# A change to a kernel

A Trainium2 kernel in raw Bass. Each change is traced through the code before it is run; then its result is given, and at the end why.

## The inputs

From the reference program:

~~~python
kernel_name = 'mk_gnn_resnorm_d1_gnn_r8_3a8f78'
_drawn_inputs = setup_inputs
def setup_inputs(seed: int=0):
    np.random.seed(seed)
    _w = jnp.asarray
    def _rec_inputs():
        import jax
        import jax.numpy as jnp
        _gk = jax.random.key(seed)
        x = -8.776e-05 + 1 * jax.random.normal(jax.random.fold_in(_gk, 1), (6250, 256), jnp.float32)
        _s = jax.random.randint(jax.random.fold_in(_gk, 2), (100000,), 0, 6250, jnp.int32)
        _d = jax.random.randint(jax.random.fold_in(_gk, 3), (100000,), 0, 6250, jnp.int32)
        _loop = jnp.arange(6250, dtype=jnp.int32)
        src = jnp.concatenate([_s, _d, _loop])
        dst = jnp.concatenate([_d, _s, _loop])
        _o = jnp.argsort(dst, stable=True)
        src = src[_o]
        dst = dst[_o]
        edge_type_16 = jax.random.randint(jax.random.fold_in(_gk, 12), (206250,), 0, 16, jnp.int32)
        edge_weight1 = jax.random.uniform(jax.random.fold_in(_gk, 13), (206250, 1), jnp.float32, 0.0, 0.999998)
        return (x, src, dst, edge_type_16, edge_weight1)
    x, src, dst, edge_type_16, edge_weight1 = _rec_inputs()
    def _L0_gnn_setup():
        import jax, jax.numpy as jnp
        import numpy as np
        N_NODES = 2500
        N_EDGES = 40000
        NUM_RELS = 16
        IN_FEAT = 256
        OUT_FEAT = 256
        key = jax.random.key(seed)
        k_h, k_w, k_n, k_s, k_d, k_r = jax.random.split(key, 6)
        h = jax.random.normal(k_h, (N_NODES, IN_FEAT), dtype=jnp.float32)
        weight = jax.random.normal(k_w, (NUM_RELS, IN_FEAT, OUT_FEAT), dtype=jnp.float32)
        norm = jax.random.uniform(k_n, (N_EDGES, 1), dtype=jnp.float32)
        src = jax.random.randint(k_s, (N_EDGES,), 0, N_NODES, dtype=jnp.int32)
        dst = jax.random.randint(k_d, (N_EDGES,), 0, N_NODES, dtype=jnp.int32)
        rel_type = jax.random.randint(k_r, (N_EDGES,), 0, NUM_RELS, dtype=jnp.int32)
        return {'h': h, 'weight': weight, 'norm': norm, 'src': src, 'dst': dst, 'rel_type': rel_type}
    _L0_gnn_all = _L0_gnn_setup()
    _L0_gnn_in = {k: v for k, v in _L0_gnn_all.items() if k in ('weight',)}
    del _L0_gnn_all
    return {'x': x, 'src': src, 'dst': dst, 'edge_type_16': edge_type_16, 'edge_weight1': edge_weight1, 'L0_gnn_weight': _L0_gnn_in['weight']}
def setup_inputs(seed=0):
    import zlib
    import numpy as np
    out = dict(_drawn_inputs(seed))
    spreads = {}
    factors = {}
    for name, (base, spread) in spreads.items():
        noise = np.random.default_rng([zlib.crc32(name.encode()), seed]).standard_normal(out[name].shape)
        drawn = base * np.exp(spread * noise) if base else spread * noise
        out[name] = jnp.asarray(drawn.astype(out[name].dtype))
    for name, factor in factors.items():
        out[name] = (out[name] * factor).astype(out[name].dtype)
    return out
~~~

## The kernel

This version passes the check below. Parts that the changes do not touch are left out, as marked.

~~~python
from contextlib import ExitStack
from math import ceil, sqrt
import concourse.bass as bass
from concourse import mybir
ALU = mybir.AluOpType
ACT = mybir.ActivationFunctionType
AX_X = mybir.AxisListType.X
F32 = mybir.dt.float32
F32R = mybir.dt.float32r
I32 = mybir.dt.int32
P = 128
EPS = 1e-5
SB = 128
UNIT = 4
SPREAD = 3.9
def windows(nodes, edges):
    degree = edges / nodes
    sigma = sqrt(degree)
    tiles = ceil((degree * SB + SPREAD * sigma * sqrt(SB)) / P)
    spans = []
    for b in range(0, SB, UNIT):
        first = degree * b - SPREAD * sigma * sqrt(b)
# ... lines 23 to 25 left out
    for t in range(tiles):
        units = [b for b, (first, last) in enumerate(spans) if first <= t <= last]
        found.append((UNIT * units[0], UNIT * (units[-1] + 1)))
    return found
def build(nc, x, src, dst, rel, norm, weight, out):
    N, F = x.shape
    E = src.shape[0]
    R = weight.shape[0]
    KH = F // P
    NB = ceil(N / SB)
    LAST = N - (NB - 1) * SB
    WIN = windows(N, E)
    CT = len(WIN)
    CE = CT * P
    WMAX = max(end - first for first, end in WIN) * R
    GN = 512 // R
    GROUPS = SB // GN
    OPEN = 2
    RING = 10
    BATCH = 7
    SROW = 330
    SROWS = E // SROW
    SP_ = 125
    SC = SROWS // SP_
    TAIL = 2 * CE
    PAD_DST = 1 << 19
    assert NB % 2 == 1 and 2 * CT % RING == 0 and CT % BATCH == 0 and GROUPS % OPEN == 0
    assert SROWS * SROW == E and SP_ * SC == SROWS and NB <= P and TAIL <= E
    group_tiles = []
    for g in range(GROUPS):
        hit = [t for t, (first, end) in enumerate(WIN) if first < (g + 1) * GN and end > g * GN]
        group_tiles.append((hit[0], hit[-1]))
    EVAC_LAG = 5
    PREPARE = (1, 2, 4, 6, 8, 12)
    PREPARE_0 = tuple(t + 19 for t in PREPARE)
    SEEK_ROW, SEEK_GATHER, SEEK_EDGE, SEEK_TURN, SEEK_TABLE = 2, 5, 10, 11, 13
    OPTIONAL = (CT - 2, CT - 1)
    CONFIRM = 3
    PRODUCT_FROM = 4
    NORM_AT = 10
    products_after = []
    done_products = 0
    for t in range(CT):
        upto = 0 if t < PRODUCT_FROM else ceil(KH * R * (t - PRODUCT_FROM + 1) / (CT - PRODUCT_FROM))
        products_after.append(upto - done_products)
        done_products = upto
    ET = 125
    NT = E // ET
    NR = 125
    NN = N // NR
    assert NT * ET == E and NN * NR == N and KH * P == F and ET <= P
    acc = nc.dram_tensor("acc", [N, F], F32, kind="Internal").ap()
    tail = nc.dram_tensor("tail", [4, TAIL + CE], I32, kind="Internal").ap()
    norm_i = norm.rearrange("e a -> (e a)").bitcast(I32)
    with ExitStack() as ctx:
        def sb(name, shape, dt=F32):
            return ctx.enter_context(nc.sbuf_tensor(name, shape, dt))
        def sem(name):
            return ctx.enter_context(nc.semaphore(name))
        w_sb = sb("w_sb", [P, R, KH, F])
        ident = sb("ident", [P, P])
        earlier = sb("earlier", [P, P])
        rel_iota = sb("rel_iota", [P, R])
        eps_col = sb("eps_col", [P, 1])
        ones = sb("ones", [P, 1])
        bound_row = sb("bound_row", [P, NB])
        bound_col = sb("bound_col", [P, 1])
        sample_i = sb("sample_i", [P, SC], I32)
        sample = sb("sample", [P, SC])
        below = sb("below", [P, SC, NB])
        hit_row = sb("hit_row", [P, 1])
# ... lines 97 to 105 left out
        rawf = sb("rawf", [CT, 3, P])
        meta = sb("meta", [P, 2, 4, CT])
        idx = sb("idx", [P, 2, CT], I32)
        key_a = sb("key_a", [P, CT])
        key = sb("key", [P, 2, CT])
        key_in = sb("key_in", [P, CT])
        key_hit = sb("key_hit", [P, CT])
        late_hits = sb("late_hits", [1, 2, len(OPTIONAL)], I32)
        hits = sb("hits", [P, 1])
        total = sb("total", [P, 1])
        win_base = sb("win_base", [P, CT])
        win_width = sb("win_width", [P, CT])
        block_base = sb("block_base", [P, NB + 1])
        col_iota = sb("col_iota", [P, WMAX])
        rows = sb("rows", [P, CT, F])
        hi = sb("hi", [P, RING, F], F32R)
        lo = sb("lo", [P, RING, F], F32R)
        onehot = sb("onehot", [P, RING, WMAX], F32R)
        a_sb = sb("a_sb", [P, 2, KH, R, SB])
        xr = sb("xr", [P, F])
        z = sb("z", [P, F])
        z_stat = sb("z_stat", [P, 6])
        z_mv = sb("z_mv", [P, 2])
        z_std = sb("z_std", [P, 1])
        z_rstd = sb("z_rstd", [P, 1])
        z_out = sb("z_out", [P, F])
        flag_f = sb("flag_f", [1, 1])
        flag_i = sb("flag_i", [1, 1], I32)
        g_src = sb("g_src", [P, 1], I32)
        g_dst = sb("g_dst", [P, 1], I32)
        g_rel = sb("g_rel", [P, 1], I32)
        g_norm = sb("g_norm", [P, 1])
        g_dstf = sb("g_dstf", [P, 1])
        g_relf = sb("g_relf", [P, 1])
        g_dstw = sb("g_dstw", [P, P])
        g_rows = sb("g_rows", [P, F])
        g_cur = sb("g_cur", [P, F])
        g_msg = sb("g_msg", [P, F])
        g_msgT = sb("g_msgT", [P, KH, P])
        g_mask = sb("g_mask", [P, R])
        g_y = sb("g_y", [P, F])
# ... lines 147 to 156 left out
        ps_a = ctx.enter_context(nc.psum_tensor("ps_a", [P, OPEN, KH, GN * R], F32))
        ps_m = ctx.enter_context(nc.psum_tensor("ps_m", [P, 512], F32))
        ps_f = ctx.enter_context(nc.psum_tensor("ps_f", [P, 512], F32))
        ps_z = ctx.enter_context(nc.psum_tensor("ps_z", [P, 2, 512], F32))
        ps_t = ps_m[:, 0:KH * P].rearrange("p (k e) -> p k e", k=KH)
        ps_d = ps_z[:, 1, 0:P]
        ps_r = ps_a[:, :, 0, :]
        ps_s = ps_z[:, 0, 0:F]
        s_w = sem("s_w")
        s_const = sem("s_const")
        s_acc = sem("s_acc")
# ... lines 168 to 204 left out
        s_hi = sem("s_hi")
        s_lo = sem("s_lo")
        s_tile = sem("s_tile")
        s_evac = sem("s_evac")
        s_prod = sem("s_prod")
        s_xr = sem("s_xr")
# ... lines 211 to 216 left out
        s_flag = sem("s_flag")
        s_total = sem("s_total")
        s_totalt = sem("s_totalt")
        s_go = sem("s_go")
        s_k = sem("s_k")
        s_base = sem("s_base")
        s_width = sem("s_width")
        s_ones = sem("s_ones")
        s_late = sem("s_late")
        s_late_hits = sem("s_late_hits")
        s_hitsum = sem("s_hitsum")
        s_rows = [sem(f"s_rows{t}") for t in range(CT)]
        block = ctx.enter_context(nc.Block())
        G = slice(0, ET)
        def at(b, per, more):
            u, k = b
            return k * per + more if u is None else u * (2 * per) + (k * per + more)
        def wait(eng, s, b, per, more):
            if b[0] is None and at(b, per, more) <= 0:
                return
            eng.wait_ge(s, at(b, per, more))
        def blocks(eng, one):
            one((None, 0), True, False, False)
            one((None, 1), True, True, False)
            one((None, 2), True, True, True)
            with eng.Fori(1, (NB - 1) // 2) as u:
                one((u, 1), True, True, True)
                one((u, 2), True, True, True)
            one((None, NB), False, True, True)
            one((None, NB + 1), False, False, True)
        def ring_slot(b, t):
            return (b[1] * CT + t) % RING
        def fast_sync(sp):
            def load_edges(b, first, arrays):
                if isinstance(b, int):
                    if b > 0:
                        sp.wait_ge(s_split, b)
                        sp.wait_ge(s_rawt, b)
                for a, v in enumerate(arrays):
                    sp.dma_start(raw[:, a, :], v[bass.ds(first, CE)].rearrange("(j p) -> j p", p=P)).then_inc(s_raw, 16)
            edges = (src, dst, rel, norm_i)
            tails = [tail[a, :] for a in range(4)]
            load_edges(0, 0, edges)
            sp.dma_start(sample_i[0:SP_, :], dst.rearrange("(p c e) -> p c e", c=SC, e=SROW)[:, :, 0],
                         allow_slow_non_contiguous=True).then_inc(s_sample, 16)
            sp.dma_start(xr[:, :], x[0:SB, :]).then_inc(s_xr, 16)
            sp.wait_ge(s_table, 1)
            load_edges(1, sp.value_load(first_i[0:1, 1:2], min_val=0, max_val=E - CE), edges)
            sp.dma_start(w_sb[:, :, :, :], weight.rearrange("r (k p) n -> p r k n", p=P)).then_inc(s_w, 16)
            for a, v in enumerate(edges):
                sp.dma_start(tail[a, 0:TAIL].rearrange("(p e) -> p e", p=64),
                             v[E - TAIL:E].rearrange("(p e) -> p e", p=64)).then_inc(s_tail, 16)
            sp.wait_ge(s_padset, 2)
            for a in range(4):
                sp.dma_start(tail[a, TAIL:TAIL + CE].rearrange("(p e) -> p e", p=64),
                             pad_i[:, int(a == 1), :]).then_inc(s_tail, 16)
            load_edges(2, sp.value_load(first_i[0:1, 2:3], min_val=0, max_val=E - CE), edges)
            with sp.Fori(1, NB - 3) as b:
                sp.wait_ge(s_split, b + 2)
                sp.wait_ge(s_rawt, b + 2)
                sp.sem_inc(s_tick, 1)
                load_edges(None, sp.value_load(first_i[0:1, bass.ds(b + 2, 1)], min_val=0, max_val=E - CE), edges)
                sp.wait_ge(s_z, b)
                sp.sem_inc(s_tick, 1)
                sp.dma_start(out[bass.ds(b * SB - SB, SB), :], z_out[:, :]).then_inc(s_out, 16)
                sp.dma_start(xr[:, :], x[bass.ds(b * SB, SB), :]).then_inc(s_xr, 16)
            for b in range(NB - 3, NB):
                if b == NB - 3:
                    sp.wait_ge(s_tail, 8 * 16)
                    load_edges(NB - 1, sp.value_load(first_i[0:1, NB - 1:NB], min_val=0, max_val=TAIL), tails)
                if b == NB - 2:
                    load_edges(NB, TAIL, tails)
                sp.wait_ge(s_z, b)
                rows_of = min(SB, N - b * SB)
                sp.dma_start(out[(b - 1) * SB:b * SB, :], z_out[:, :]).then_inc(s_out, 16)
                sp.dma_start(xr[0:rows_of, :], x[b * SB:b * SB + rows_of, :]).then_inc(s_xr, 16)
            sp.wait_ge(s_z, NB)
            sp.dma_start(out[(NB - 1) * SB:N, :], z_out[0:LAST, :]).then_inc(s_out, 16)
            sp.wait_ge(s_out, NB * 16)
        def fast_pool(pool):
            pool.memset(ident[:, :], 0.0).then_inc(s_const, 1)
            pool.iota(bound_row[:, :], [[SB, NB]], base=0, channel_multiplier=0,
                      allow_small_or_imprecise_dtypes=True).then_inc(s_const, 1)
            pool.iota(bound_col[:, :], [[0, 1]], base=0, channel_multiplier=SB,
                      allow_small_or_imprecise_dtypes=True).then_inc(s_const, 1)
            pool.wait_ge(s_const, 3)
            pool.affine_select(out=ident[:, :], in_=ident[:, :], compare_op=ALU.not_equal, fill=1.0,
                               base=0, pattern=[[-1, P]], channel_multiplier=1).then_inc(s_const, 1)
            pool.memset(pad_i[:, 0, :], 0).then_inc(s_padset, 1)
            pool.memset(pad_i[:, 1, :], PAD_DST).then_inc(s_padset, 1)
            pool.iota(block_base[:, :], [[SB * R, NB + 1]], base=0, channel_multiplier=0,
                      allow_small_or_imprecise_dtypes=True).then_inc(s_const, 1)
            pool.iota(col_iota[:, :], [[1, WMAX]], base=0, channel_multiplier=0,
                      allow_small_or_imprecise_dtypes=True).then_inc(s_const, 1)
            for width, t0, t1 in runs([(end - first) * R for first, end in WIN]):
                pool.memset(win_width[:, t0:t1], float(width)).then_inc(s_width, 1)
            gathered = [pool.alloc_register(f"gathered{t}") for t in OPTIONAL]
            last_row = pool.to_reg(N - 1)
            def gather(b, t):
                pool.indirect_dma_start(rows[:, t, :], None, x,
                                        bass.IndirectOffsetOnAxis(ap=idx[:, b[1] % 2, t:t + 1], axis=0),
                                        bounds_check=last_row, oob_is_err=False).then_inc(s_rows[t], 16)
            def confirm():
                for t, count in zip(OPTIONAL, gathered):
                    pool.wait_ge(s_rows[t], count)
                pool.sem_inc(s_late, 1)
            def gather_block(b, sums, products, rows_):
                if not sums:
                    return
                for t in range(CT):
                    if t == 0:
                        wait(pool, s_keys, b, 1, 1)
                    if t % BATCH == 0:
                        wait(pool, s_lo, b, 2 * CT, 2 * (t + BATCH - CT))
                        pool.sem_inc(s_tick, 1)
                    if t == CONFIRM and not (b[0] is None and b[1] == 0):
                        confirm()
                    if b[0] is None and b[1] == 0:
                        if t == SEEK_GATHER:
                            pool.wait_ge(s_hitrow, 1)
                            pool.indirect_dma_start(hit_dst[0:NB, :], None, dst.rearrange("(r e) -> r e", e=SROW),
                                                    bass.IndirectOffsetOnAxis(ap=hit_row_i[0:NB, :], axis=0),
                                                    bounds_check=SROWS - 1, oob_is_err=False).then_inc(s_hit, 16)
                        gather(b, t)
                        if t in OPTIONAL:
# ... lines 342 to 355 left out
        def fast_vector(dve):
            nf = [0]
            def done(ins):
                ins.then_inc(s_f, 1)
                nf[0] += 1
                dve.wait_ge(s_f, nf[0])
            def seek_samples():
                dve.wait_ge(s_sample, 16)
                done(dve.tensor_copy(sample[0:SP_, :], sample_i[0:SP_, :]))
                for c in range(SC):
                    dve.tensor_scalar(below[0:SP_, c, :], bound_row[0:SP_, :], sample[0:SP_, c:c + 1], None,
                                      ALU.is_gt).then_inc(s_seek, 1)
            B = slice(0, NB)
            def seek_row():
                dve.wait_ge(s_seekt, 1)
                done(dve.tensor_scalar(hit_row[B, :], ps_f[B, 0:1], -1.0, 0.0, ALU.add, ALU.max))
                dve.tensor_copy(hit_row_i[B, :], hit_row[B, :]).then_inc(s_hitrow, 1)
            def seek_edge():
                dve.wait_ge(s_hit, 16)
                done(dve.tensor_scalar(hit_cmp[B, :], hit_dst[B, :], bound_col[B, :], None, ALU.is_lt))
                done(dve.reduce_sum(hit_cnt[B, :], hit_cmp[B, :], axis=AX_X))
                dve.scalar_tensor_tensor(out=first_edge[B, :], in0=hit_row[B, :], scalar=float(SROW),
                                         in1=hit_cnt[B, :], op0=ALU.mult, op1=ALU.add).then_inc(s_first, 1)
            def seek_table():
                dve.wait_ge(s_firstt, 1)
                done(dve.tensor_scalar(first_row[0:1, 0:NB - 1], ps_f[0:1, 64:64 + NB - 1], float(E - CE), None,
                                       ALU.min))
                done(dve.tensor_scalar(first_row[0:1, NB - 1:NB], ps_f[0:1, 64 + NB - 1:64 + NB],
                                       float(-(E - TAIL)), 0.0, ALU.add, ALU.max))
                dve.tensor_copy(first_i[0:1, :], first_row[0:1, :]).then_inc(s_table, 1)
            def split_edges(b):
                wait(dve, s_raw, b, 64, 64)
                wait(dve, s_rawt, b, 1, 0)
                dve.tensor_copy(rawf[:, :, :], raw[:, 0:3, :]).then_inc(s_split, 1)
            def keys(b):
                k = b[1] % 2
                wait(dve, s_meta_f, b, 1, 1)
                m = meta[:, k, :, :]
                dve.tensor_copy(idx[:, k, :], m[:, 0, :]).then_inc(s_k, 1)
                dve.scalar_tensor_tensor(out=key_a[:, :], in0=m[:, 1, :], scalar=float(R), in1=m[:, 2, :],
# ... lines 396 to 398 left out
                dve.scalar_tensor_tensor(out=key[:, k, :], in0=key_a[:, :], scalar=base, in1=win_base[:, :],
                                         op0=ALU.subtract, op1=ALU.subtract).then_inc(s_k, 1)
                wait(dve, s_k, b, 6, 3)
                dve.sem_inc(s_keys, 1)
# ... lines 403 to 411 left out
            def convert_hits(b):
                wait(dve, s_hitsum, b, 1, 0)
                dve.tensor_copy(late_hits[0:1, b[1] % 2, :], ps_f[0:1, 300:300 + len(OPTIONAL)]).then_inc(s_late_hits, 1)
            def normalise(b):
                wait(dve, s_prod, b, 1, -1)
                wait(dve, s_xr, b, 16, -16)
                dve.tensor_tensor(z[:, :], xr[:, :], ps_z[:, b[1] % 2, 0:F], ALU.add).then_inc(s_zadd, 1)
                wait(dve, s_zadd, b, 1, -1)
                dve.bn_stats(z_stat[:, :], z[:, :]).then_inc(s_zvar, 1)
                wait(dve, s_zvar, b, 2, -3)
                dve.sem_inc(s_tick, 1)
                dve.bn_aggr(z_mv[:, :], z_stat[:, :]).then_inc(s_zvar, 1)
                wait(dve, s_zstd, b, 1, -1)
                dve.reciprocal(z_rstd[:, :], z_std[:, :]).then_inc(s_go, 1)
                wait(dve, s_go, b, 1, -1)
                wait(dve, s_out, b, 16, -32)
                dve.tensor_scalar(z_out[:, :], z[:, :], z_mv[:, 0:1], z_rstd[:, :],
                                  ALU.subtract, ALU.mult).then_inc(s_z, 1)
            def tile_block(b, sums, products, rows_):
                for t in range(CT):
                    if sums:
                        slot = ring_slot(b, t)
                        if t == prepare(b)[0]:
                            next_edges(split_edges, b)
                        if t == prepare(b)[3]:
                            next_edges(keys, b)
                        if t == prepare(b)[5]:
                            next_edges(convert_hits, b)
                        if not products and t in seek:
                            seek[t]()
                        first, end = WIN[t]
                        wait(dve, s_tile, b, CT, t + 1 - RING)
                        dve.tensor_scalar(onehot[:, slot, 0:(end - first) * R], col_iota[:, 0:(end - first) * R],
                                          key[:, b[1] % 2, t:t + 1], None, ALU.is_equal).then_inc(s_lo, 1)
                        wait(dve, s_hi, b, CT, t + 1)
                        dve.scalar_tensor_tensor(out=lo[:, slot, :], in0=rows[:, t, :], scalar=meta[:, b[1] % 2, 3, t:t + 1],
                                                 in1=hi[:, slot, :].bitcast(F32), op0=ALU.mult,
                                                 op1=ALU.subtract).then_inc(s_lo, 1)
                    if rows_ and t == NORM_AT:
                        normalise(b)
            for base, t0, t1 in runs([first * R for first, _ in WIN]):
                dve.memset(win_base[:, t0:t1], float(base)).then_inc(s_base, 1)
            dve.memset(total[:, :], 0.0).then_inc(s_base, 1)
            dve.memset(ones[:, :], 1.0).then_inc(s_ones, 1)
            dve.memset(eps_col[:, :], EPS).then_inc(s_ones, 1)
            split_edges((None, 0))
            dve.wait_ge(s_base, len(runs([first for first, _ in WIN])) + 1)
            dve.wait_ge(s_width, len(runs([end - first for first, end in WIN])))
            dve.wait_ge(s_const, 6)
            keys((None, 0))
# ... lines 462 to 471 left out
        def runs(values):
            starts = [n for n, v in enumerate(values) if n == 0 or v != values[n - 1]]
            return [(values[n], n, m) for n, m in zip(starts, starts[1:] + [len(values)])]
        def prepare(b):
            return PREPARE_0 if b[0] is None and b[1] == 0 else PREPARE
        def next_edges(step, b):
            step((b[0], b[1] + 1))
        def fast_scalar(act):
            def copy_edges(b):
                k = b[1] % 2
                wait(act, s_rawt, b, 1, 1)
                wait(act, s_lo, b, 2 * CT, -2 * CT)
                act.activation(meta[:, k, :, :], ps_m[:, 0:4 * CT].rearrange("p (a t) -> p a t", a=4),
                               ACT.Copy).then_inc(s_meta_f, 1)
            def evacuate(b, g):
                wait(act, s_tile, b, CT, group_tiles[g][1] + 1)
                if g == 0:
                    wait(act, s_prod, b, 1, -1)
                for h in range(KH):
                    act.activation(a_sb[:, b[1] % 2, h, :, g * GN:(g + 1) * GN],
                                   ps_a[:, g % OPEN, h, :].rearrange("p (n r) -> p r n", r=R),
                                   ACT.Copy).then_inc(s_evac, 1)
            def tile_block(b, sums, products, rows_):
                for t in range(CT):
                    if sums:
                        if t == prepare(b)[2]:
                            next_edges(copy_edges, b)
                        slot = ring_slot(b, t)
                        if t in OPTIONAL:
                            wait(act, s_late, b, 1, 1)
                        else:
                            wait(act, s_rows[t], b, 16, 16)
                        wait(act, s_tile, b, CT, t + 1 - RING)
                        if t == 0:
                            wait(act, s_meta_f, b, 1, 1)
                        act.activation(hi[:, slot, :], rows[:, t, :], ACT.Copy,
                                       scale=meta[:, b[1] % 2, 3, t:t + 1]).then_inc(s_hi, 1)
                    for g in range(GROUPS):
                        due = group_tiles[g][1] + EVAC_LAG
                        if sums and t == due:
                            evacuate(b, g)
                        if products and t == due - CT:
                            evacuate((b[0], b[1] - 1), g)
                    if rows_ and t == NORM_AT:
                        if b[0] is None and b[1] == 2:
                            act.wait_ge(s_ones, 2)
                        wait(act, s_zvar, b, 2, -2)
                        act.activation(z_std[:, :], z_mv[:, 1:2], ACT.Sqrt, bias=eps_col[:, :]).then_inc(s_zstd, 1)
            copy_edges((None, 0))
            blocks(act, tile_block)
        def fast_tensor(pe):
            def seek_count():
                pe.wait_ge(s_ones, 2)
                pe.wait_ge(s_seek, SC)
                for c in range(SC):
                    ins = pe.matmul(ps_f[0:NB, 0:1], below[0:SP_, c, :], ones[0:SP_, :], start=c == 0,
                                    stop=c == SC - 1)
                ins.then_inc(s_seekt, 1)
            def seek_turn():
                pe.wait_ge(s_first, 1)
                pe.transpose(ps_f[0:1, 64:64 + NB], first_edge[0:NB, :], ident[0:NB, 0:NB]).then_inc(s_firstt, 1)
            def sum_hits(b):
                wait(pe, s_k, b, 6, 5)
                wait(pe, s_late_hits, b, 1, -1)
                pe.matmul(ps_f[0:1, 300:300 + len(OPTIONAL)], ones[:, :], key_hit[:, OPTIONAL[0]:OPTIONAL[-1] + 1],
                          start=True, stop=True).then_inc(s_hitsum, 1)
            def turn_edges(b):
                wait(pe, s_split, b, 1, 1)
                wait(pe, s_meta_f, b, 1, 0)
                pe.sem_inc(s_tick, 1)
                for a in range(4):
                    v = rawf[:, a, :] if a < 3 else raw[:, a, :].bitcast(F32)
                    ins = pe.transpose(ps_m[:, a * CT:(a + 1) * CT], v, ident[0:CT, 0:CT])
                ins.then_inc(s_rawt, 1)
            def product(b, n):
                r, h = n // KH, n % KH
                if n == 0:
                    if b[0] is None and b[1] == 1:
                        pe.wait_ge(s_w, 16)
                    wait(pe, s_evac, b, GROUPS * KH, 0)
                    wait(pe, s_zadd, b, 1, -2)
                ins = pe.matmul(ps_z[:, (b[1] + 1) % 2, 0:F], a_sb[:, (b[1] + 1) % 2, h, r, :], w_sb[:, r, h, :],
                                start=n == 0, stop=n == KH * R - 1)
                if n == KH * R - 1:
                    ins.then_inc(s_prod, 1)
            def tile_block(b, sums, products, rows_):
                n = 0
                for t in range(CT):
                    if sums:
                        slot = ring_slot(b, t)
                        if t == prepare(b)[1]:
                            next_edges(turn_edges, b)
                        if t == prepare(b)[4]:
                            next_edges(sum_hits, b)
                        if t == SEEK_TURN and not products:
                            seek_turn()
                        wait(pe, s_lo, b, 2 * CT, 2 * t + 2)
                        first, end = WIN[t]
                        groups = [g for g in range(GROUPS) if first < (g + 1) * GN and end > g * GN]
                        for g in groups:
                            if group_tiles[g][0] == t:
                                wait(pe, s_evac, b, GROUPS * KH, KH * (g + 1 - OPEN))
                        for h in range(KH):
                            for part in (hi, lo):
                                for g in groups:
                                    begin, stop = max(first, g * GN), min(end, (g + 1) * GN)
                                    opens = group_tiles[g][0] == t and part is hi
                                    ins = pe.matmul(
                                        ps_a[:, g % OPEN, h, (begin - g * GN) * R:(stop - g * GN) * R],
                                        part[:, slot, h * P:(h + 1) * P],
                                        onehot[:, slot, (begin - first) * R:(stop - first) * R],
                                        start=opens, stop=False, skip_group_check=True)
                        ins.then_inc(s_tile, 1)
                    if products:
                        for _ in range(products_after[t]):
                            product(b, n)
                            n += 1
            pe.wait_ge(s_const, 4)
            turn_edges((None, 0))
            seek_count()
            blocks(pe, tile_block)
            pe.wait_ge(s_totalt, 1)
            pe.matmul(ps_f[0:1, 256:257], total[:, :], ones[:, :], start=True, stop=True).then_inc(s_flag, 1)
        def uncounted(eng):
            eng.wait_ge(s_flag, 3)
            return eng.value_load(flag_i[0:1, 0:1], min_val=0, max_val=1)
        def general_sync(sp):
            sp.dma_start(acc, x).then_inc(s_acc, 16)
            sp.wait_ge(s_start, 1)
            sp.wait_ge(s_acc, 16)
            with sp.Fori(0, NT) as i:
                sp.wait_ge(s_free, i + 1)
                sp.sem_inc(s_tick, 1)
                at = bass.ds(i * ET, ET)
                sp.dma_start(g_src[G, :], src[at].rearrange("(p a) -> p a", a=1)).then_inc(s_meta, 16)
                sp.dma_start(g_dst[G, :], dst[at].rearrange("(p a) -> p a", a=1)).then_inc(s_meta, 16)
                sp.dma_start(g_rel[G, :], rel[at].rearrange("(p a) -> p a", a=1)).then_inc(s_meta, 16)
                sp.dma_start(g_norm[G, :], norm[at, :]).then_inc(s_meta, 16)
            sp.wait_ge(s_free, NT + 1)
            with sp.Fori(0, NN) as t:
                sp.dma_start(g_rows[0:NR, :], acc[bass.ds(t * NR, NR), :]).then_inc(s_nin, 16)
                sp.wait_ge(s_nout, t + 1)
                sp.sem_inc(s_tick, 1)
                sp.dma_start(out[bass.ds(t * NR, NR), :], n_out[0:NR, :]).then_inc(s_nst, 16)
                sp.wait_ge(s_nst, t * 16 + 16)
                sp.sem_inc(s_tick, 1)
        def general_pool(pool):
# ... lines 619 to 628 left out
            with pool.Fori(0, NT) as i:
                pool.wait_ge(s_meta, i * 64 + 64)
                pool.sem_inc(s_tick, 1)
                pool.indirect_dma_start(g_rows[G, :], None, x, bass.IndirectOffsetOnAxis(ap=g_src[G, :], axis=0),
                                        bounds_check=last_row, oob_is_err=False).then_inc(s_row, 16)
                pool.indirect_dma_start(g_cur[G, :], None, acc, bass.IndirectOffsetOnAxis(ap=g_dst[G, :], axis=0),
                                        bounds_check=last_row, oob_is_err=False).then_inc(s_cur, 16)
                pool.wait_ge(s_upd, i + 1)
                pool.sem_inc(s_tick, 1)
                pool.indirect_dma_start(acc, bass.IndirectOffsetOnAxis(ap=g_toi[G, :], axis=0), g_cur[G, :], None,
                                        bounds_check=last_row, oob_is_err=False).then_inc(s_store, 16)
                pool.wait_ge(s_store, i * 16 + 16)
                pool.sem_inc(s_free, 1)
        def general_vector(dve):
            dve.wait_ge(s_const, 9)
            with dve.Fori(0, NT) as i:
                n = 0
                c = i * 11
                def done(ins):
                    ins.then_inc(s_v, 1)
                dve.wait_ge(s_meta, i * 64 + 64)
                done(dve.tensor_copy(g_dstf[G, :], g_dst[G, :]))
# ... lines 651 to 681 left out
            L = slice(0, NR)
            with dve.Fori(0, NN) as t:
# ... lines 684 to 694 left out
                dve.tensor_scalar(n_out[L, :], g_rows[L, :], n_mv[L, 0:1], n_rstd[L, :],
                                  ALU.subtract, ALU.mult).then_inc(s_v, 1)
                dve.wait_ge(s_v, c + 4)
                dve.sem_inc(s_nout, 1)
        def general_scalar(act):
            with act.Fori(0, NT) as i:
                act.wait_ge(s_tp, i * 3 + 2)
                act.activation(g_msgT[:, :, 0:ET], ps_t[:, :, 0:ET], ACT.Copy).then_inc(s_tc, 1)
            with act.Fori(0, NN) as t:
                act.wait_ge(s_nvar, t + 1)
                act.activation(n_std[0:NR, :], n_mv[0:NR, 1:2], ACT.Sqrt, bias=eps_col[0:NR, :]).then_inc(s_nstd, 1)
        def general_tensor(pe):
            with pe.Fori(0, NT) as i:
                pe.wait_ge(s_v, i * 11 + 5)
                for k in range(KH):
                    pe.transpose(ps_t[:, k, 0:ET], g_msg[G, k * P:(k + 1) * P], ident[G, 0:ET]).then_inc(s_tp, 1)
                pe.transpose(ps_d[G, 0:ET], g_dstw[G, 0:ET], ident[G, 0:ET]).then_inc(s_tp, 1)
                pe.wait_ge(s_tc, i + 1)
                for r in range(R):
                    if r >= 2:
                        pe.wait_ge(s_relu, i * R + r - 1)
                    for k in range(KH):
                        ins = pe.matmul(ps_r[G, r % 2, 0:F], g_msgT[:, k, 0:ET], w_sb[:, r, k, :],
                                        start=k == 0, stop=k == KH - 1)
                    ins.then_inc(s_rel, 1)
                pe.wait_ge(s_relu, i * R + R)
                pe.matmul(ps_s[G, :], g_eq[G, 0:ET], g_y[G, :], start=True, stop=True).then_inc(s_sum, 1)
        @block.sync
        def _(sp):
            fast_sync(sp)
            with sp.If(uncounted(sp) == 1):
                general_sync(sp)
        @block.gpsimd
        def _(pool):
            fast_pool(pool)
            with pool.If(uncounted(pool) == 1):
                general_pool(pool)
        @block.vector
        def _(dve):
            fast_vector(dve)
            with dve.If(uncounted(dve) == 1):
                general_vector(dve)
        @block.scalar
        def _(act):
            fast_scalar(act)
            with act.If(uncounted(act) == 1):
                general_scalar(act)
        @block.tensor
        def _(pe):
            fast_tensor(pe)
            with pe.If(uncounted(pe) == 1):
                general_tensor(pe)
_INS = ["x", "src", "dst", "edge_type_16", "edge_weight1", "L0_gnn_weight"]
def kernel(**inputs):
# ... lines 749 to 753 left out
    for name in _INS:
        a = np.ascontiguousarray(inputs[name])
        arrays[f"in_{name}"] = a
        args.append(nc.dram_tensor(f"in_{name}", a.shape, mybir.dt.from_np(a.dtype), kind="ExternalInput").ap())
    out = nc.dram_tensor("out", inputs["x"].shape, F32, kind="ExternalOutput").ap()
    build(nc, *args, out)
    return run_bass_kernel_spmd(nc, [arrays], core_ids=[0]).results[0]["out"]
~~~

## The check

Each version is built for the chip and then run in the instruction-level simulator with its race detector on. The run must end, and the outputs must be finite and agree with the reference within bounds. A version can fail by a data race, a semaphore race, a deadlock, NaN or inf, wrong values, a read of memory that it has not written, or a refusal by the build. The simulator fills memory that was never written with NaN and refuses most reads of bytes that still belong to an earlier tile. The race detector takes semaphore waits and drains, with what follows from them, as order. Queue order serves between TensorE's matmuls and transposes, except in the row-tile case below; on another engine it does not order a compute instruction's write after an earlier compute instruction's read, whatever the distance. It also counts as data races, when nothing orders them, two engines on one PSUM bank and 32-partition quadrant, reads included; two matmuls from different row tiles of one tiling mode into one bank and quadrant; and two Pool instructions in which different Q7 cores both read or both write the same 16 partitions, the cores being counted from each operand's start partition. A wait on an engine's compute instruction covers its earlier compute instructions. Most reads of SBUF or PSUM bytes last written under another tensor's name are refused, padding included.

## Change 1, to the kernel above

~~~diff
--- before.py
+++ after.py
@@ -42,6 +42,7 @@
     GROUPS = SB // GN
     OPEN = 2
     RING = 10
+    ROWS = 14
     BATCH = 7
     SROW = 330
     SROWS = E // SROW
@@ -49,7 +50,7 @@
     SC = SROWS // SP_
     TAIL = 2 * CE
     PAD_DST = 1 << 19
-    assert NB % 2 == 1 and 2 * CT % RING == 0 and CT % BATCH == 0 and GROUPS % OPEN == 0
+    assert NB % 2 == 1 and 2 * CT % RING == 0 and 2 * CT % ROWS == 0 and ROWS >= 2 * BATCH and CT % BATCH == 0 and GROUPS % OPEN == 0
     assert SROWS * SROW == E and SP_ * SC == SROWS and NB <= P and TAIL <= E
     group_tiles = []
     for g in range(GROUPS):
@@ -59,6 +60,8 @@
     PREPARE = (1, 2, 4, 6, 8, 12)
     PREPARE_0 = tuple(t + 19 for t in PREPARE)
     SEEK_ROW, SEEK_GATHER, SEEK_EDGE, SEEK_TURN, SEEK_TABLE = 2, 5, 10, 11, 13
+    WEIGHTS_AT = {2 * n + 1: n for n in range(R)}
+    WEIGHTS_BEFORE = 7
     OPTIONAL = (CT - 2, CT - 1)
     CONFIRM = 3
     PRODUCT_FROM = 4
@@ -80,9 +83,11 @@
     with ExitStack() as ctx:
         def sb(name, shape, dt=F32):
             return ctx.enter_context(nc.sbuf_tensor(name, shape, dt))
+        fast = ExitStack()
+        def sbf(name, shape, dt=F32):
+            return fast.enter_context(nc.sbuf_tensor(name, shape, dt))
         def sem(name):
             return ctx.enter_context(nc.semaphore(name))
-        w_sb = sb("w_sb", [P, R, KH, F])
         ident = sb("ident", [P, P])
         earlier = sb("earlier", [P, P])
         rel_iota = sb("rel_iota", [P, R])
@@ -117,11 +122,10 @@
         win_width = sb("win_width", [P, CT])
         block_base = sb("block_base", [P, NB + 1])
         col_iota = sb("col_iota", [P, WMAX])
-        rows = sb("rows", [P, CT, F])
+        rows = sb("rows", [P, ROWS, F])
         hi = sb("hi", [P, RING, F], F32R)
         lo = sb("lo", [P, RING, F], F32R)
         onehot = sb("onehot", [P, RING, WMAX], F32R)
-        a_sb = sb("a_sb", [P, 2, KH, R, SB])
         xr = sb("xr", [P, F])
         z = sb("z", [P, F])
         z_stat = sb("z_stat", [P, 6])
@@ -129,6 +133,13 @@
         z_std = sb("z_std", [P, 1])
         z_rstd = sb("z_rstd", [P, 1])
         z_out = sb("z_out", [P, F])
+        w_raw = sb("w_raw", [P, 2, KH, F])
+        w_hi = sbf("w_hi", [P, R, KH, F], F32R)
+        w_lo = sbf("w_lo", [P, R, KH, F], F32R)
+        a_hi = sbf("a_hi", [P, 2, KH, R, SB], F32R)
+        a_lo = sbf("a_lo", [P, 2, KH, R, SB], F32R)
+        fast.close()
+        w_sb = sb("w_sb", [P, R, KH, F])
         flag_f = sb("flag_f", [1, 1])
         flag_i = sb("flag_i", [1, 1], I32)
         g_src = sb("g_src", [P, 1], I32)
@@ -225,7 +236,11 @@
         s_late = sem("s_late")
         s_late_hits = sem("s_late_hits")
         s_hitsum = sem("s_hitsum")
+        s_whi = sem("s_whi")
+        s_wlo = sem("s_wlo")
+        s_alo = sem("s_alo")
         s_rows = [sem(f"s_rows{t}") for t in range(CT)]
+        s_wraw = [sem(f"s_wraw{n}") for n in range(2)]
         block = ctx.enter_context(nc.Block())
         G = slice(0, ET)
         def at(b, per, more):
@@ -244,6 +259,8 @@
                 one((u, 2), True, True, True)
             one((None, NB), False, True, True)
             one((None, NB + 1), False, False, True)
+        def rows_slot(b, t):
+            return (b[1] * CT + t) % ROWS
         def ring_slot(b, t):
             return (b[1] * CT + t) % RING
         def fast_sync(sp):
@@ -260,9 +277,14 @@
             sp.dma_start(sample_i[0:SP_, :], dst.rearrange("(p c e) -> p c e", c=SC, e=SROW)[:, :, 0],
                          allow_slow_non_contiguous=True).then_inc(s_sample, 16)
             sp.dma_start(xr[:, :], x[0:SB, :]).then_inc(s_xr, 16)
+            def load_weights(n):
+                if n >= 2:
+                    sp.wait_ge(s_wlo, n - 1)
+                sp.dma_start(w_raw[:, n % 2, :, :], weight[n, :, :].rearrange("(k p) n -> p k n", p=P))                    .then_inc(s_wraw[n % 2], 16)
+            for n in range(WEIGHTS_BEFORE):
+                load_weights(n)
             sp.wait_ge(s_table, 1)
             load_edges(1, sp.value_load(first_i[0:1, 1:2], min_val=0, max_val=E - CE), edges)
-            sp.dma_start(w_sb[:, :, :, :], weight.rearrange("r (k p) n -> p r k n", p=P)).then_inc(s_w, 16)
             for a, v in enumerate(edges):
                 sp.dma_start(tail[a, 0:TAIL].rearrange("(p e) -> p e", p=64),
                              v[E - TAIL:E].rearrange("(p e) -> p e", p=64)).then_inc(s_tail, 16)
@@ -270,6 +292,8 @@
             for a in range(4):
                 sp.dma_start(tail[a, TAIL:TAIL + CE].rearrange("(p e) -> p e", p=64),
                              pad_i[:, int(a == 1), :]).then_inc(s_tail, 16)
+            for n in range(WEIGHTS_BEFORE, R):
+                load_weights(n)
             load_edges(2, sp.value_load(first_i[0:1, 2:3], min_val=0, max_val=E - CE), edges)
             with sp.Fori(1, NB - 3) as b:
                 sp.wait_ge(s_split, b + 2)
@@ -313,7 +337,7 @@
             gathered = [pool.alloc_register(f"gathered{t}") for t in OPTIONAL]
             last_row = pool.to_reg(N - 1)
             def gather(b, t):
-                pool.indirect_dma_start(rows[:, t, :], None, x,
+                pool.indirect_dma_start(rows[:, rows_slot(b, t), :], None, x,
                                         bass.IndirectOffsetOnAxis(ap=idx[:, b[1] % 2, t:t + 1], axis=0),
                                         bounds_check=last_row, oob_is_err=False).then_inc(s_rows[t], 16)
             def confirm():
@@ -327,7 +351,7 @@
                     if t == 0:
                         wait(pool, s_keys, b, 1, 1)
                     if t % BATCH == 0:
-                        wait(pool, s_lo, b, 2 * CT, 2 * (t + BATCH - CT))
+                        wait(pool, s_lo, b, 2 * CT, 2 * (t + BATCH - ROWS))
                         pool.sem_inc(s_tick, 1)
                     if t == CONFIRM and not (b[0] is None and b[1] == 0):
                         confirm()
@@ -427,10 +451,22 @@
                 wait(dve, s_out, b, 16, -32)
                 dve.tensor_scalar(z_out[:, :], z[:, :], z_mv[:, 0:1], z_rstd[:, :],
                                   ALU.subtract, ALU.mult).then_inc(s_z, 1)
+            def lower_part(b, g):
+                for h in range(KH):
+                    wait(dve, s_evac, b, GROUPS * KH, KH * g + h + 1)
+                    at_g = slice(g * GN, (g + 1) * GN)
+                    dve.tensor_tensor(a_lo[:, b[1] % 2, h, :, at_g],
+                                      ps_a[:, g % OPEN, h, :].rearrange("p (n r) -> p r n", r=R),
+                                      a_hi[:, b[1] % 2, h, :, at_g].bitcast(F32), ALU.subtract).then_inc(s_alo, 1)
             def tile_block(b, sums, products, rows_):
                 for t in range(CT):
                     if sums:
                         slot = ring_slot(b, t)
+                        if not products and t in WEIGHTS_AT:
+                            n = WEIGHTS_AT[t]
+                            dve.wait_ge(s_whi, n + 1)
+                            dve.tensor_tensor(w_lo[:, n, :, :], w_raw[:, n % 2, :, :],
+                                              w_hi[:, n, :, :].bitcast(F32), ALU.subtract).then_inc(s_wlo, 1)
                         if t == prepare(b)[0]:
                             next_edges(split_edges, b)
                         if t == prepare(b)[3]:
@@ -444,9 +480,15 @@
                         dve.tensor_scalar(onehot[:, slot, 0:(end - first) * R], col_iota[:, 0:(end - first) * R],
                                           key[:, b[1] % 2, t:t + 1], None, ALU.is_equal).then_inc(s_lo, 1)
                         wait(dve, s_hi, b, CT, t + 1)
-                        dve.scalar_tensor_tensor(out=lo[:, slot, :], in0=rows[:, t, :], scalar=meta[:, b[1] % 2, 3, t:t + 1],
+                        dve.scalar_tensor_tensor(out=lo[:, slot, :], in0=rows[:, rows_slot(b, t), :], scalar=meta[:, b[1] % 2, 3, t:t + 1],
                                                  in1=hi[:, slot, :].bitcast(F32), op0=ALU.mult,
                                                  op1=ALU.subtract).then_inc(s_lo, 1)
+                    for g in range(GROUPS):
+                        due = group_tiles[g][1] + EVAC_LAG + 1
+                        if sums and t == due:
+                            lower_part(b, g)
+                        if products and t == due - CT:
+                            lower_part((b[0], b[1] - 1), g)
                     if rows_ and t == NORM_AT:
                         normalise(b)
             for base, t0, t1 in runs([first * R for first, _ in WIN]):
@@ -488,12 +530,16 @@
                 if g == 0:
                     wait(act, s_prod, b, 1, -1)
                 for h in range(KH):
-                    act.activation(a_sb[:, b[1] % 2, h, :, g * GN:(g + 1) * GN],
+                    act.activation(a_hi[:, b[1] % 2, h, :, g * GN:(g + 1) * GN],
                                    ps_a[:, g % OPEN, h, :].rearrange("p (n r) -> p r n", r=R),
                                    ACT.Copy).then_inc(s_evac, 1)
             def tile_block(b, sums, products, rows_):
                 for t in range(CT):
                     if sums:
+                        if not products and t in WEIGHTS_AT:
+                            n = WEIGHTS_AT[t]
+                            act.wait_ge(s_wraw[n % 2], 16 * (n // 2 + 1))
+                            act.activation(w_hi[:, n, :, :], w_raw[:, n % 2, :, :], ACT.Copy).then_inc(s_whi, 1)
                         if t == prepare(b)[2]:
                             next_edges(copy_edges, b)
                         slot = ring_slot(b, t)
@@ -504,7 +550,7 @@
                         wait(act, s_tile, b, CT, t + 1 - RING)
                         if t == 0:
                             wait(act, s_meta_f, b, 1, 1)
-                        act.activation(hi[:, slot, :], rows[:, t, :], ACT.Copy,
+                        act.activation(hi[:, slot, :], rows[:, rows_slot(b, t), :], ACT.Copy,
                                        scale=meta[:, b[1] % 2, 3, t:t + 1]).then_inc(s_hi, 1)
                     for g in range(GROUPS):
                         due = group_tiles[g][1] + EVAC_LAG
@@ -547,11 +593,14 @@
                 r, h = n // KH, n % KH
                 if n == 0:
                     if b[0] is None and b[1] == 1:
-                        pe.wait_ge(s_w, 16)
-                    wait(pe, s_evac, b, GROUPS * KH, 0)
+                        pe.wait_ge(s_wlo, R)
+                    wait(pe, s_alo, b, GROUPS * KH, 0)
                     wait(pe, s_zadd, b, 1, -2)
-                ins = pe.matmul(ps_z[:, (b[1] + 1) % 2, 0:F], a_sb[:, (b[1] + 1) % 2, h, r, :], w_sb[:, r, h, :],
-                                start=n == 0, stop=n == KH * R - 1)
+                terms = ((a_hi, w_hi), (a_hi, w_lo), (a_lo, w_hi))
+                for m, (a_part, w_part) in enumerate(terms):
+                    ins = pe.matmul(ps_z[:, (b[1] + 1) % 2, 0:F], a_part[:, (b[1] + 1) % 2, h, r, :],
+                                    w_part[:, r, h, :], start=n == 0 and m == 0,
+                                    stop=n == KH * R - 1 and m == len(terms) - 1)
                 if n == KH * R - 1:
                     ins.then_inc(s_prod, 1)
             def tile_block(b, sums, products, rows_):
@@ -570,7 +619,7 @@
                         groups = [g for g in range(GROUPS) if first < (g + 1) * GN and end > g * GN]
                         for g in groups:
                             if group_tiles[g][0] == t:
-                                wait(pe, s_evac, b, GROUPS * KH, KH * (g + 1 - OPEN))
+                                wait(pe, s_alo, b, GROUPS * KH, KH * (g + 1 - OPEN))
                         for h in range(KH):
                             for part in (hi, lo):
                                 for g in groups:
@@ -597,6 +646,7 @@
             return eng.value_load(flag_i[0:1, 0:1], min_val=0, max_val=1)
         def general_sync(sp):
             sp.dma_start(acc, x).then_inc(s_acc, 16)
+            sp.dma_start(w_sb[:, :, :, :], weight.rearrange("r (k p) n -> p r k n", p=P)).then_inc(s_w, 16)
             sp.wait_ge(s_start, 1)
             sp.wait_ge(s_acc, 16)
             with sp.Fori(0, NT) as i:
@@ -704,6 +754,7 @@
                 act.wait_ge(s_nvar, t + 1)
                 act.activation(n_std[0:NR, :], n_mv[0:NR, 1:2], ACT.Sqrt, bias=eps_col[0:NR, :]).then_inc(s_nstd, 1)
         def general_tensor(pe):
+            pe.wait_ge(s_w, 16)
             with pe.Fori(0, NT) as i:
                 pe.wait_ge(s_v, i * 11 + 5)
                 for k in range(KH):
~~~

### Trace

1. Hunks in diff order.
 - `ROWS = 14` and asserts: ring depth for `rows`.
 - `WEIGHTS_AT`, `WEIGHTS_BEFORE`: weight n is split at tile 2n+1; seven loads come early.
 - `fast` ExitStack, `sbf`; `w_sb` moves; `rows` becomes `[P, ROWS, F]`; `a_sb` goes.
 - `w_raw`, `w_hi`, `w_lo`, `a_hi`, `a_lo`; `fast.close()`, then `w_sb`, `flag_f`, `flag_i` and the `g_*` tensors reuse those bytes.
 - New semaphores `s_whi`, `s_wlo`, `s_alo`, `s_wraw[2]`.
 - `rows_slot`; `load_weights` on sync in two runs; the old weight load is removed.
 - Gather target and its `s_lo` threshold.
 - Vector: `lower_part`, the `w_lo` subtraction, `rows` slot.
 - Scalar: `a_hi`, `w_hi`, `rows` slot.
 - Tensor: three-term product, `s_alo` in place of `s_evac`.
 - General path: `w_sb` loaded there, with a wait on `s_w`.

2. Constants. N=6250, E=206250, degree 33, sigma 5.745. `tiles` = ceil((4224+253.5)/128) = 35, so CT=35, CE=4480, NB=49. 70%10=0, 70%14=0, 14>=14, 35%7=0, so the assert holds. GN=32, GROUPS=4. Group tile ranges, from spread at the group edges, are about 0..9, 7..17, 15..26, 23..34.

3. Space. The four big buffers take 32 KiB each, 131072 bytes. `rows` 14336, `hi` and `lo` 20480, `onehot` at most about 17920 (28 nodes of 16 relations), `w_raw` 4096, `xr`, `z`, `z_out` 3072. The remaining visible tables and the edge buffers come to roughly 14 KB. That is near 200 KiB against about 208 usable. Some declarations (lines 97 to 105) are left out, but their users show `hit_dst` and `hit_cmp` of 330 words and `raw` of 2 KiB, already counted. The tensors after `fast.close()` overlay the 128 KiB and add nothing. It fits.

4. Can a gather overwrite a row still in use? At t=14 of block 0 the wait is 2*(14+7-14)=14, so tiles 0..6 are finished; gathers 14..20 go to slots 0..6, those of tiles 0..6. Block 1, t=0: slot 35%14=7, wait 70-14=56, tiles 0..27 finished; tiles 35..41 replace 21..27. A middle block (u=5, b=2): 12*35=420, 420%14=0, same as 70%14 used by the static index, since each trip advances 70 tiles. The scalar read is covered because Vector waits `s_hi` t+1 before the `lo` that counts. Closed by `2 * (t + BATCH - ROWS)`.

5. Does the shorter lookahead deadlock with the optional tiles 33 and 34? Scalar there waits `s_late`, which Pool raises at t=3 of the next block. Pool must first pass t=0: `s_lo` through tile 27 and `s_keys`, made at t=25 in block 0 and t=4 otherwise. Neither needs tile 33. The next threshold, t=7, needs all 35 tiles, but confirm has passed by then. The lines deciding whether an optional gather runs are left out; a skipped gather leaves a finite row from 14 tiles earlier in that slot, multiplied by a zero one-hot as before. No cycle.

6. Weight loading. `load_weights(n)` for n>=2 waits `s_wlo` n-1, so weight n-2 is finished before its half of `w_raw` is overwritten. Scalar waits `s_wraw[n % 2]` at 16*(n//2+1): one load in flight per semaphore, so the count is unambiguous. n=6 needs `s_wlo` 5, from Vector at t=9, before sync waits on `s_table`. At t=13 Vector does n=6, then `seek_table`. Only then does sync load block 1's edges, the tails and n=7, wanted at t=15. n=15 needs `s_wlo` 14, given at t=27, wanted at t=31. Block 1's edges, wanted at t=20, were issued before n=7; block 2's come after the weights and are wanted at t=1 of block 1. SEEK_EDGE at t=10 needs Pool's gather at t=5, which depends on `s_hitrow` from t=2. No cycle.

7. Is every `w_hi`, `w_lo` byte written before its read? `WEIGHTS_AT` covers n=0..15 at t=1..31 and the branch runs only with `sums` and not `products`, block 0. Product n=0 of block 1 waits `s_wlo` 16; Vector reached it through `s_whi`, so `w_hi` is covered too.

8. PSUM. `ps_a` has one bank per (g%2, h): 16*32*4 = 2 KiB. Scalar reads bank (g,h) and raises `s_evac`; Vector waits `KH * g + h + 1`, so it reads that bank only after Scalar has left it, while Scalar may be on the other h. Two engines reading one bank at once would be a collision, and this count excludes it. Tensor reopens the bank after `s_alo` >= 8k+2(g-1): for g=2, group 0 done by Vector; for g=0, groups 0..2 of the previous block; for g=1, all eight counts.

9. Does `s_alo` arrive in time? Vector finishes groups at t = 15, 23, 32 and 40-35=5 of the next block. Tensor needs group 0 at t=15; Vector's t=15 needs only tiles through 5 from the one-hot ring, plus tile 9 via Scalar's evacuation at t=14. Group 1 at t=23 is the same with tile 17. Tensor's product at t=4 waits for Vector's t=5. Vector reaches it needing `s_meta_f` from Scalar t=4, which needs the transposes at Tensor t=2, already past, and old tile 31 from the ring. Scalar at t=4 also evacuates group 3, needing old tile 34. Tensor's next own demand, `sum_hits` at t=6, waits on keys from Vector t=4. No cycle. In block NB `products` is set without `sums` and t=5 still runs `lower_part((None, 48), 3)`.

10. `a_lo`, `a_hi` reuse. `evacuate` g=0 waits `s_prod` >= b-1, so the product that read slot b%2 is complete. Vector writes `a_lo` after `s_evac`, hence after that. Inside the loop `(u,0)` gives 2u with parity 0, matching the block index.

11. Operand legality. `lower_part` has one PSUM and one SBUF input, shapes [P,16,32] all round; the Trainium skill allows at most one PSUM tensor input on VectorE. The `w_lo` subtraction has two SBUF inputs from partition 0, the same quadrant. F32R outputs are written by Scalar and Vector, as `hi` and `lo` are. The product starts once at n=0, m=0, writes 256 columns in one bank, and omits only lo times lo, a second-order residue. The last matmul of n=31 carries `s_prod`.

12. Overlay. `w_sb` covers `w_hi`; `flag_f` lands in `w_lo`. Could the flag write race a product? The flag comes from `ps_f[0:1, 256:257]`, whose matmul follows all products and raises `s_flag`; TensorE matmuls complete in program order. Part of the flag code is left out, but its input exists only then. `uncounted` waits `s_flag` 3 before any `w_sb` load, and `general_tensor` waits `s_w`. The closed stack's tensors are still used as addresses; nothing printed shows a refusal.

13. Weighing. No fault was met. The riskiest new access is Vector's read of `ps_a` after Scalar's, closed by `wait(dve, s_evac, b, GROUPS * KH, KH * g + h + 1)` and by Tensor's `s_alo` wait. What remains open is the aliasing under a closed stack and unseen lines. The forecast is a pass.

Verdict before the run: it passes the check (chance of passing: 80 in 100).

### Result

The version passed the check.

## Why change 1 passed

A near version deadlocked:

~~~text
DeadlockException: Deadlock detected!
simulate(): machine quiescent with 34 timeline(s) still parked — deadlock:
  core 0 I-2310: parked on SemWait { wait: SyncWait { sync_type: semaphore, id: 201, ant_name: Some("s_wraw0"), wait_mode: sem_ge_imm, wait_value: Some(64), wait_reg: None }, receive_overhead_ns: 8 }
  core 0 I-3217: parked on SemWait { wait: SyncWait { sync_type: semaphore, id: 141, ant_name: Some("s_lo"), wait_mode: sem_ge_imm, wait_value: Some(28), wait_reg: None }, receive_overhead_ns: 29 }
[cut]
~~~

From that version to this one:

~~~diff
--- before.py
+++ after.py
@@ -62,5 +62,5 @@
     SEEK_ROW, SEEK_GATHER, SEEK_EDGE, SEEK_TURN, SEEK_TABLE = 2, 5, 10, 11, 13
     WEIGHTS_AT = {2 * n + 1: n for n in range(R)}
-    WEIGHTS_BEFORE = 6
+    WEIGHTS_BEFORE = 7
     OPTIONAL = (CT - 2, CT - 1)
     CONFIRM = 3
~~~

The weakest point is the ring between sync and Vector around `s_table`. Sync waits `sp.wait_ge(s_table, 1)` between two runs of `load_weights`. Vector raises `s_table` in `seek_table` at t=13, and at that tile it first takes weight 6, since `WEIGHTS_AT` maps 13 to 6, and waits `s_whi` 7. Scalar at t=13 therefore waits `s_wraw[0]` at 16*(6//2+1) = 64. Load 6 must be issued before sync stops on `s_table`. `WEIGHTS_BEFORE = 7` does that: loads 0 to 6 come first, and load 6 waits only `s_wlo` 5, given at t=9. Weight 7 is wanted at t=15, after t=13.

With `WEIGHTS_BEFORE = 6`, load 6 stands behind the `s_table` wait. The message shows `s_wraw0` parked at 64, the fourth load of that half, which is weight 6. Scalar waits for sync, sync for Vector's `seek_table`, and Vector for Scalar's `s_whi`. The wait on `s_lo` 28 is a follower; both Tensor at t=13 and Pool at t=21 wait for that value, and the message does not say which.

The rule comes from the code: a wait cannot be met by an increment queued behind it. The message confirms it.

On a chip. No chip run of this version is shown, and a pass in the simulator leaves that open.

The trace in hindsight. The forecast was right. Step 6 decided it, placing load 6 before the `s_table` wait and load 7 after t=13.
Step 5, "t=4 otherwise", is false: `keys` runs at `prepare(b)[3]`, which is t=6.
Step 9, "Vector reaches it needing `s_meta_f`", is false for t=5, since that wait is in `keys` at t=6; "`sum_hits` at t=6 waits on keys from Vector t=4" is false, the tiles being 8 and 6. "old tile 31 from the ring" is off by one: at t=5 the count `t + 1 - RING` is -4, so 31 old tiles must be done, the last being tile 30. No cycle appears with the right values.
The group ranges of step 2, the space total of step 3, the skipped gather of step 5 and the flag path of step 12 rested partly on left-out lines. The pass settles the doubt about space and about tensors used after `fast.close()`, for this build and simulator.

To carry over. When loads on an in-order queue are split around a wait, list each load's first consumer and check that every load consumed at or before the tile that raises the awaited semaphore is issued ahead of that wait, counting what the raising engine does earlier in the same tile.
